# A change to a kernel

A Trainium2 kernel in raw Bass for eight cores. Each change is traced through the code before it is run; then its result is given, and at the end why.

## The inputs

From the reference program:

~~~python
kernel_name = 'mk_macaron_d1_jaxref_r8_2299a0'
~~~

The reference program's inputs, by name, type and shape, before any split over the cores:

~~~text
L0_attn_x: float32 [4, 1024, 128]
L0_attn_Wq: float32 [128, 128]
L0_attn_bq: float32 [128]
L0_attn_Wk: float32 [128, 128]
L0_attn_bk: float32 [128]
L0_attn_Wv: float32 [128, 128]
L0_attn_bv: float32 [128]
L0_attn_Wo: float32 [128, 128]
L0_attn_bo: float32 [128]
L0_ffn_Wg: float32 [128, 8]
L0_ffn_bg: float32 [8]
L0_ffn_W1: float32 [8, 128, 512]
L0_ffn_b1: float32 [8, 512]
L0_ffn_W2: float32 [8, 512, 128]
L0_ffn_b2: float32 [8, 128]
~~~

## The kernel

This version passes the check below. Parts that the changes do not touch are left out, as marked.

~~~python
from contextlib import ExitStack
import numpy as np
import concourse.bass as bass
import concourse.mybir as mybir
F32 = mybir.dt.float32
F32R = mybir.dt.float32r
U32 = mybir.dt.uint32
ALU = mybir.AluOpType
ACT = mybir.ActivationFunctionType
AX = mybir.AxisListType
P = 128
D = 128
B, S = 4, 1024
CORES = 8
CORES_PER_SEQ = CORES // B
OWN = S // CORES_PER_SEQ
TILES = S // P
EPS = 1e-5
E = 8
F = 512
HC = F // P
CH = 512
CT = CH // P
W_RING = 4
# ... lines 25 to 31 stand in the diff
BUSY_LOGITS = 2, 3
BUSY_TAIL = 4
BUSY = {("turn_xn",): 6, ("turn_max",): 1}
BUSY |= {("max", 1, n): 1 if n < 4 else 2 for n in range(8)}
BUSY_EARLY, BUSY_SCORES = 4, 4
BUSY_DEN = 13
OWN_FIRST = 1
UNIT = 2
LAG = 2
H, DH = 16, 8
HG = 4
G = H // HG
SLOT = P // HG
ROWS = SLOT // DH
# ... lines 46 to 48 left out
QT = OWN // P
# ... lines 50 to 60 left out
def wait(eng, sem, n):
    if n > 0:
        eng.wait_ge(sem, n)
# ... lines 64 to 76 left out
    def sem(self, name):
        return self.ctx.enter_context(self.nc.semaphore(f"{self.tag}_{name}"))
class Kept:
    def __init__(self, nc, ctx):
        k = Scope(nc, ctx, "kept")
        self.x_all = k.sb("x_all", [P, TILES * D])
        self.cst = k.sb("cst", [P, C_END])
        self.ident = self.cst[:, C_ID:C_ID + P]
        self.half_power = k.sb("half_power", [P, CT])
        self.w_hi = k.sb("w_hi", [P, E, 2 * F], F32R)
        self.w_lo = k.sb("w_lo", [P, E, 2 * F], F32R)
# ... lines 88 to 93 left out
        self.xn_t = self.turned[:, 0:2, :]
        halves = self.turned[:, :, :].rearrange("p (n a) (b s) -> p n (a b) s", n=2, b=2)
        self.xn_keys, self.own_keys = halves[:, 0], halves[:, 1]
        self.region = k.sb("region", [P, W_RING * 2 * F])
        self.raw = [self.region[:, 0:OWN], self.region[:, OWN:OWN + S]]
        self.xn_others = self.region[:, 3 * F:4 * F]
        self.att_w_raw = self.region[:, (W_RING // 2) * 2 * F:][:, 0:MATS * D].rearrange("p (m d) -> p m d", m=MATS)
        self.att_w = [k.sb(f"att_w_{p}", [P, MATS, D], F32R) for p in ("hi", "lo")]
        self.wo = k.sb("wo", [P, G, D])
        self.b_qk = k.sb("b_qk", [P, MATS])
        self.b_v = k.sb("b_v", [P, 1])
        self.wo_flat = k.sb("wo_flat", [P, D])
        self.b_o = k.sb("b_o", [P, D])
        self.rope = k.sb("rope", [P, 2, S])
        self.xn = k.sb("xn", [P, QT, D])
        self.att_stats = k.sb("att_stats", [P, QT, 6])
        self.att_mean_var = k.sb("att_mean_var", [P, QT, 2])
        self.att_var_eps = k.sb("att_var_eps", [P, QT])
        self.att_rstd = k.sb("att_rstd", [P, QT])
# ... lines 113 to 117 left out
        self.neg_max_part = k.sb("neg_max_part", [P, 2, QT, HG])
# ... lines 119 to 121 left out
        self.var_ready = k.sem("var_ready")
        self.rstd_ready = k.sem("rstd_ready")
        self.xn_ready = k.sem("xn_ready")
        self.xhi_ready = k.sem("xhi_ready")
        self.xlo_ready = k.sem("xlo_ready")
# ... lines 127 to 134 left out
def part(h):
    return slice(h * OWN, (h + 1) * OWN)
def att_statistics(dve, kept, h):
    base = 2 * QT * h
    for t in range(QT):
        at = slice(h * OWN + t * P, h * OWN + (t + 1) * P)
        dve.bn_stats(kept.att_stats[:, t, :], kept.x_all[:, at]).then_inc(kept.ln_step, 1)
    dve.wait_ge(kept.ln_step, base + QT)
    for t in range(QT):
        dve.bn_aggr(kept.att_mean_var[:, t, :], kept.att_stats[:, t, :]).then_inc(kept.ln_step, 1)
    dve.wait_ge(kept.ln_step, base + 2 * QT)
    dve.tensor_scalar(kept.att_var_eps[:, :], kept.att_mean_var[:, :, 1], EPS, None, ALU.add).then_inc(kept.var_ready, 1)
def att_root(pool, kept, h):
    pool.wait_ge(kept.var_ready, h + 1)
    pool.tensor_tensor(kept.att_rstd[:, :], kept.att_var_eps[:, :], kept.half_power[:, :], ALU.pow).then_inc(kept.rstd_ready, 1)
def att_normalise(dve, kept, h):
    dve.wait_ge(kept.rstd_ready, h + 1)
    for t in range(QT):
        at = slice(h * OWN + t * P, h * OWN + (t + 1) * P)
        dve.tensor_scalar(kept.xn[:, t, :], kept.x_all[:, at], kept.att_mean_var[:, t, 0:1],
                          kept.att_rstd[:, t:t + 1], ALU.subtract, ALU.mult).then_inc(kept.xn_ready, 1)
def project(pe, kept, out, m, h):
    if h == 1:
        return pe.matmul(out, kept.att_w_raw[:, m, :], kept.xn_others, start=True, stop=True)
    return three_pass(pe, out, [w[:, m, :] for w in kept.att_w], [kept.xn_t[:, p, part(h)] for p in range(2)], True, True)
def rotate(dve, kept, m, h, made, swapped, filled, read):
    a, b = kept.xn[:, :, :].rearrange("p t d -> p (t d)"), kept.raw[m][:, part(h)]
# ... lines 162 to 168 stand in the diff
    dve.tensor_tensor(high, a, b, ALU.add).then_inc(kept.high_ready[m], 1)
    dve.wait_ge(kept.high_ready[m], h + 1)
# ... lines 171 to 176 stand in the diff
def slot_rows(kept, n):
    return kept.cst[:, C_SLOT:C_SLOT + HG].unsqueeze(2).to_broadcast([P, HG, n])
def fill_spread(pool, kept):
    pool.memset(kept.spread[:, :].bitcast(F32), 0.0).then_inc(kept.spread_filled, 1)
    pool.wait_ge(kept.spread_filled, 1)
    out = kept.spread[:, ROWS:].rearrange("p (j c) -> p j c", j=HG)[:, :, 0:SLOT:ROWS]
    pool.tensor_copy(out, kept.ident[:, 0:HG * DH].rearrange("p (j d) -> p j d", j=HG)).then_inc(kept.spread_filled, 1)
def spread(kept, j, r):
    return kept.spread[:, j * P + ROWS - r:(j + 1) * P + ROWS - r]
def place_queries(sp, kept, out, g, done):
    rows = slice(g * P // ROWS, (g + 1) * P // ROWS)
    for r, p in enumerate((kept.high, kept.high, kept.low)):
        sp.dma_start(out[r::ROWS, :].bitcast(F32), p[QUERY][rows, :].bitcast(F32)).then_inc(done, 16)
def place_keys(sp, kept, out, g, j, h, done, low_waited=None):
    rows = slice((g * HG + j) * DH, (g * HG + j + 1) * DH)
    for r, p in ((0, kept.high), (2, kept.high), (1, kept.low)):
        if p is kept.low and low_waited is not None:
            sp.wait_ge(*low_waited)
        sp.dma_start(out[j * SLOT + r:(j + 1) * SLOT:ROWS, j, :].bitcast(F32),
                     p[KEY][rows, part(h)].bitcast(F32)).then_inc(done, 16)
def ffn_phase(nc, tag, kept, n_tokens, ffn, first, c_dram, out_dram):
    NCH = n_tokens // CH
    LAST = NCH * E - 1
    x_all, ident, w_hi, w_lo, xn_t = kept.x_all, kept.ident, kept.w_hi, kept.w_lo, kept.xn_t
    iota = kept.cst[:, C_IOTA:C_IOTA + CT * E].rearrange("p (t e) -> p t e", e=E)
    with ExitStack() as ctx:
        ph = Scope(nc, ctx, tag)
        if first:
            w_raw = kept.region[:, :].rearrange("p (r f) -> p r f", r=W_RING)
            b_rows = ph.sb("b_rows", [BIASES, P])
        h = ph.sb("h", [P, H_RING, HC, CH])
        h_hi = ph.sb("h_hi", [P, 2, HC, CH], F32R)
        h_lo = ph.sb("h_lo", [P, 2, HC, CH], F32R)
        y_part = ph.sb("y_part", [P, 2, CH])
        y_sum = ph.sb("y_sum", [P, NCH, CH])
        stats = ph.sb("stats", [P, CT, 6])
        mean_var = ph.sb("mean_var", [P, CT, 2])
        var_eps = ph.sb("var_eps", [P, CT])
        rstd = ph.sb("rstd", [P, CT])
        xn = kept.xn
        xn_whole = ph.sb("xn_whole", [P, CH])
# ... lines 218 to 229 left out
        numerator = ph.sb("numerator", [P, CT, E])
        comb = ph.sb("comb", [P, CT, E])
        last_weight = ph.sb("last_weight", [P, CT])
        c_rows = ph.sb("c_rows", [E, CH])
        c_wide = ph.sb("c_wide", [P, C_RING, CH])
        h_ps = ph.psum("h_ps", [P, HC, CH])
        y_ps = ph.psum("y_ps", [P, 2, CH])
        t_ps = ph.psum("t_ps", [P, CH])
        g_bank = ph.psum("g_bank", [P, CH])
        y_last = y_part[:, LAST % 2, :]
        def last_ps(t):
            return h_ps[:, t, 0:P]
        def own_pair(n):
            return h_ps[:, 2 * n:2 * n + 2, :]
# ... lines 244 to 250 stand in the diff
        w_high = ph.sem("w_high")
        w_high_act = ph.sem("w_high_act")
        w_split = ph.sem("w_split")
        dve_step = ph.sem("dve_step")
        var_ready = ph.sem("var_ready")
        rstd_ready = ph.sem("rstd_ready")
        xn_ready = ph.sem("xn_ready")
        t_filled = ph.sem("t_filled")
        t_drained = ph.sem("t_drained")
        xhi_ready = ph.sem("xhi_ready")
        xlo_ready = ph.sem("xlo_ready")
        g_filled = ph.sem("g_filled")
        shift_ready = ph.sem("shift_ready")
        logit_read = ph.sem("logit_read")
        exp_ready = ph.sem("exp_ready")
        comb_ready = ph.sem("comb_ready")
        h_filled = ph.sem("h_filled")
        gelu_done = ph.sem("gelu_done")
        c_stored = ph.sem("c_stored")
        c_copied = [ph.sem(f"c_copied{s}") for s in range(C_RING)]
        y_taken = ph.sem("y_taken")
        y_turned = ph.sem("y_turned")
        sums_added = ph.sem("sums_added")
        half_ready = ph.sem("half_ready")
        hi_ready = ph.sem("hi_ready")
        lo_ready = ph.sem("lo_ready")
        w2_done = ph.sem("w2_done")
        y_scaled = ph.sem("y_scaled")
        y_added = ph.sem("y_added")
# ... lines 280 to 285 stand in the diff
            swapped_filled = ph.sem("swapped_filled")
            bias_filled = ph.sem("bias_filled")
            bias_added = ph.sem("bias_added")
            own_max_filled = ph.sem("own_max_filled")
            own_max_read = ph.sem("own_max_read")
        LOADS = 4
        FILLED = 4 * first
        t_uses = [("xn", -1)] + [("gate", -1)] * (not first)
        for k in range(NCH):
            more = k + 1 < NCH
            t_uses += [("xn", k)] * more + [("gate", k)] * more + [("y", k)] * more
        t_uses += [("att_xn", NCH), ("att_key", NCH), ("att_query", NCH)] * first + [("y", NCH - 1)]
        def t_use(what, k):
            return t_uses.index((what, k))
        UNITS = HC // UNIT
        def unit(n):
            return slice(n * UNIT, (n + 1) * UNIT)
# ... lines 303 to 313 stand in the diff
            def store_rows(k):
                if first and k == 0:
                    sp.wait_ge(gate_taken, 1)
                else:
                    sp.wait_ge(t_drained, t_use("gate", k - 1) + 1)
                sp.dma_start(c_dram[k], c_rows[:, :]).then_inc(c_stored, 16)
                sp.wait_ge(c_stored, 16 * (k + 1))
            def widen(i):
                k, e = divmod(i, E)
                if i >= C_RING:
# ... lines 324 to 346 stand in the diff
                            widen(i)
                sp.dma_start(kept.b_qk[:, :], ffn["b_qk"]).then_inc(kept.att_loaded, 16)
                sp.dma_start(kept.rope[:, :, :], ffn["rope"].rearrange("p (m s) -> p m s", m=2)).then_inc(kept.att_loaded, 16)
                sp.dma_start(kept.b_v[:, :], ffn["b_v"].rearrange("(d o) -> d o", o=1)).then_inc(kept.att_loaded, 16)
                sp.dma_start(kept.wo_flat[:, :], ffn["Wo"]).then_inc(kept.att_loaded, 16)
# ... lines 352 to 358 stand in the diff
                        store_rows(i // E)
                    widen(i)
                sp.wait_ge(kept.first_filled, 2)
                sp.wait_ge(kept.low_ready[KEY], 1)
                for j in range(HG):
                    if j == 1:
                        sp.wait_ge(kept.low_ready[QUERY], 1)
                        place_queries(sp, kept, kept.first_query, 0, kept.query_placed[0])
                    place_keys(sp, kept, kept.own_keys, 0, j, 0, kept.own_placed[j])
            else:
                store_rows(0)
# ... lines 370 to 376 stand in the diff
        def _(pool):
            if first:
                pool.memset(kept.wo[:, :, :], 0.0).then_inc(filled, 1)
                pool.memset(kept.half_power[:, :], -0.5).then_inc(filled, 1)
                pool.memset(kept.e_base[:, :, :], float(np.e)).then_inc(filled, 1)
                pool.memset(kept.ones_row[:, :], 1.0).then_inc(filled, 1)
# ... lines 383 to 390 stand in the diff
            root(0)
            if first:
                pool.wait_ge(constants_loaded, 16)
                fill_spread(pool, kept)
            exponential(0)
            for k in range(1, NCH):
                root(k)
                exponential(k)
            if first:
                att_root(pool, kept, 0)
        @block.vector
        def _(dve):
            steps = [0]
            def step(ins):
                ins.then_inc(dve_step, 1)
                steps[0] += 1
# ... lines 407 to 422 stand in the diff
                dve.wait_ge(xhi_ready, k + 1)
                dve.wait_ge(t_drained, t_use("xn", k - 1) + 1)
                dve.tensor_tensor(xn_t[:, 1, tokens(k)], xn_whole[:, :], xn_t[:, 0, tokens(k)].bitcast(F32),
                                  ALU.subtract).then_inc(xlo_ready, 1)
            def wide(ap, n=E):
                return ap.unsqueeze(2).to_broadcast([P, CT, n])
            def gate_shift(k):
                dve.wait_ge(g_filled, k + 1)
                for t in range(CT):
                    step(dve.max(top[:, t, :], g_ps[:, t, :]))
                settled()
                dve.tensor_tensor(shifted[:, :, 0:E], g_ps[:, :, :], wide(top[:, :, 0]), ALU.subtract).then_inc(shift_ready, 1)
                dve.tensor_tensor(shifted[:, :, E], top[:, :, 1], top[:, :, 0], ALU.subtract).then_inc(shift_ready, 1)
            def gate_places(k):
                for t in range(CT):
                    step(dve.max_index(top_at[:, t, :], top[:, t, :], g_ps[:, t, :]))
                settled()
                dve.tensor_copy(top_atf[:, :, :], top_at[:, :, 0:2]).then_inc(logit_read, 1)
                dve.wait_ge(logit_read, k + 1)
                step(dve.tensor_tensor(hit[:, :, :, :], iota.unsqueeze(2).to_broadcast([P, CT, 2, E]),
                                       top_atf[:, :, :].unsqueeze(3).to_broadcast([P, CT, 2, E]), ALU.is_equal))
            def gate_weights(k):
                dve.wait_ge(exp_ready, k + 1)
                settled()
                step(dve.tensor_reduce(e_sum[:, :], e_logit[:, :, 0:E], AX.X, ALU.add))
                step(dve.tensor_scalar(e_two[:, :], e_logit[:, :, E], 1.0, None, ALU.add))
                step(dve.tensor_tensor(second_part[:, :, :], hit[:, :, 1, :], wide(e_logit[:, :, E]), ALU.mult))
                settled()
                step(dve.scalar_tensor_tensor(denominator[:, :], e_sum[:, :], 1e-8, e_two[:, :], ALU.mult, ALU.add))
                step(dve.tensor_tensor(numerator[:, :, :], hit[:, :, 0, :], second_part[:, :, :], ALU.add))
                settled()
                step(dve.reciprocal(reciprocal[:, :], denominator[:, :]))
                settled()
# ... lines 456 to 460 left out
            def scale_result(i):
# ... lines 462 to 465 left out
                dve.scalar_tensor_tensor(out, y_ps[:, i % 2, :], kept.b_col[:, E * HC + e:E * HC + e + 1],
                                         c_wide[:, i % C_RING, :], ALU.add, ALU.mult).then_inc(y_scaled, 1)
            def sum_result(i):
                k, e = divmod(i, E)
                if e == 0:
                    return
                dve.wait_ge(y_scaled, i + 1)
                wait(dve, y_added, added(i - 1))
                dve.tensor_tensor(y_sum[:, k, :], y_sum[:, k, :], y_part[:, i % 2, :], ALU.add).then_inc(y_added, 1)
            def hidden_low(i, n):
                dve.wait_ge(hi_ready, UNITS * i + (n + 1))
                wait(dve, w2_done, i - 1)
                c = unit(n)
                dve.tensor_tensor(h_lo[:, i % 2, c], h[:, i % H_RING, c], h_hi[:, i % 2, c].bitcast(F32),
                                  ALU.subtract).then_inc(lo_ready, 1)
            def add_result(k):
# ... lines 482 to 513 stand in the diff
                for e in range(E):
                    i = k * E + e
                    if i > LAG:
                        scale_result(i - LAG - 1)
                    if not first_chunk and e == LAG:
                        sum_result(i - LAG - 1)
                    if first and last and e == 5:
                        dve.wait_ge(kept.xhi_ready, 1)
                        dve.tensor_tensor(xn_t[:, 1, part(0)], t_ps[:, :], xn_t[:, 0, part(0)].bitcast(F32),
                                          ALU.subtract).then_inc(t_drained, 1)
                    if not last and e == 0:
                        if first:
                            dve.wait_ge(x_rest, 16)
                        layernorm_stats(k + 1)
                    if not last and e == 1:
                        layernorm_apply(k + 1)
# ... lines 530 to 541 left out
                    if not first_chunk and e == 2:
                        add_result(k - 1)
                        if first and last:
                            dve.wait_ge(t_drained, t_use("y", k - 1) + 1)
                            att_statistics(dve, kept, 0)
                    if first and last and e == 3:
                        att_normalise(dve, kept, 0)
                        dve.wait_ge(bias_filled, 1)
                        dve.tensor_tensor(kept.b_o[:, :], kept.b_o[:, :], g_bank[:, 0:D], ALU.add).then_inc(bias_added, 1)
                    if first and last and e in (5, 6):
                        m, what = ((KEY, "att_key"), (QUERY, "att_query"))[e - 5]
                        n = t_use(what, NCH) + 1
# ... lines 554 to 560 left out
                    if first and first_chunk and e + SPLIT_AHEAD < E:
                        split(e + SPLIT_AHEAD)
                    if first and first_chunk and e + SPLIT_AHEAD == E:
                        dve.tensor_copy(kept.own_keys, slot_rows(kept, OWN)).then_inc(kept.first_filled, 1)
                        last_rows = ident.rearrange("p (j d r) -> p j d r", j=HG, r=ROWS)[:, :, :, ROWS - 1]
                        dve.tensor_reduce(kept.max_rows[:, :], last_rows, AX.X, ALU.add).then_inc(kept.max_rows_filled, 1)
# ... lines 567 to 586 left out
            def add_tiles():
                k = NCH - 1
                dve.wait_ge(t_filled, t_use("y", k) + 1)
                dve.tensor_tensor(x_all[:, tokens(k)], x_all[:, tokens(k)], t_ps[:, :], ALU.add).then_inc(sums_added, 1)
                dve.wait_ge(sums_added, 1)
                dve.wait_ge(half_ready, 1)
                for t in range(CT):
                    at = slice(k * CH + t * P, k * CH + (t + 1) * P)
                    dve.wait_ge(y_turned, t + 1)
                    ins = dve.scalar_tensor_tensor(x_all[:, at], last_ps(t), last_weight[:, t:t + 1], x_all[:, at], ALU.mult, ALU.add)
# ... lines 597 to 600 left out
        def _(act):
            def transposed_high(k, n):
                act.wait_ge(t_filled, n + 1)
                act.activation(xn_t[:, 0, tokens(k)], t_ps[:, :], ACT.Copy).then_inc(xhi_ready, 1)
                wait(act, xlo_ready, k)
# ... lines 606 to 615 left out
            def gelu(k, e, n):
                i = k * E + e
                if i >= H_RING:
                    act.wait_ge(lo_ready, UNITS * (i - H_RING) + n + 1)
                for c in range(n * UNIT, (n + 1) * UNIT):
                    act.wait_ge(h_filled, first + HC * i + (c + 1))
                    act.activation(h[:, i % H_RING, c, :], h_ps[:, c, :], ACT.Gelu_apprx_tanh,
                                   bias=kept.b_col[:, e * HC + c:e * HC + c + 1]).then_inc(gelu_done, 1)
            def hidden_high(i, n):
                act.wait_ge(gelu_done, HC * i + (n + 1) * UNIT)
                wait(act, w2_done, i - 1)
                act.activation(h_hi[:, i % 2, unit(n)], h[:, i % H_RING, unit(n)], ACT.Copy).then_inc(hi_ready, 1)
            def weights_high(e):
                act.wait_ge(w_loaded[e % W_RING], 32)
# ... lines 630 to 644 stand in the diff
                    i = k * E + e
                    if not last and e == 3:
# ... lines 647 to 652 stand in the diff
                        if i > 0:
                            hidden_high(i - 1, n)
                        if first_chunk and (e, n) == (GATE_AT + 1, int(first)):
                            gate_out(0, t_use("gate", -1) if not first else None)
                        if not last and (e, n) == (E - 1, UNITS - 1):
                            gate_out(k + 1, t_use("gate", k))
            bodies(body)
            for n in range(UNITS):
                hidden_high(LAST, n)
            act.wait_ge(w2_done, LAST + 1)
            act.wait_ge(y_added, added(LAST - 2))
            for t in range(CT):
                at = slice(t * P, (t + 1) * P)
                act.activation(y_last[:, at], y_ps[:, LAST % 2, at], ACT.Identity,
                               bias=kept.b_col[:, E * HC + E - 1:E * HC + E]).then_inc(y_taken, 1)
        @block.tensor
        def _(pe):
# ... lines 670 to 674 left out
            def turn_xn(k, n):
                def tile(t):
                    pe.wait_ge(xn_ready, CT * k + t + 1)
                    return pe.transpose(t_ps[:, t * P:(t + 1) * P], xn[:, t, :], ident)
                turn(n, tile)
            def logit_bias(k):
                wait(pe, logit_read, k)
                pe.matmul(g_ps[:, :, :], kept.ones_row[:, :], kept.bg_row[:, :].unsqueeze(1).to_broadcast([1, CT, E]),
                          start=True, stop=False)
            def logits(k, n):
                pe.wait_ge(t_drained, n + 1)
                for t in range(CT):
                    ins = pe.matmul(g_ps[:, t, :], xn_whole[:, t * P:(t + 1) * P], kept.wg[:, :], start=False, stop=t == CT - 1)
                ins.then_inc(g_filled, 1)
# ... lines 689 to 695 left out
                turn(n, lambda t: pe.transpose(t_ps[0:E, t * P:(t + 1) * P], comb[:, t, :], ident))
            def turn_result(k):
                pe.wait_ge(y_added, added(k * E + E - 1 - (k == NCH - 1)))
                turn(t_use("y", k), lambda t: pe.transpose(t_ps[:, t * P:(t + 1) * P], y_sum[:, k, t * P:(t + 1) * P], ident))
            def first_product(k, e):
                i = k * E + e
                def block(c, passes):
                    at = slice(c * P, (c + 1) * P)
                    return three_pass(pe, h_ps[:, c, :], [w_hi[:, e, at], w_lo[:, e, at]],
                                      [xn_t[:, p, tokens(k)] for p in range(2)], True, True, passes)
                if i == 0:
                    if first:
                        pe.wait_ge(w_high, 1)
                    pe.wait_ge(xhi_ready, 1)
# ... lines 710 to 734 stand in the diff
            def second_product(i):
                e = i % E
                wait(pe, y_scaled, i - 1)
                for c in range(HC):
                    if c % UNIT == 0:
                        pe.wait_ge(lo_ready, UNITS * i + c // UNIT + 1)
                    at = slice(F + c * P, F + (c + 1) * P)
                    ins = three_pass(pe, y_ps[:, i % 2, :], [w_hi[:, e, at], w_lo[:, e, at]],
                                     [h_hi[:, i % 2, c, :], h_lo[:, i % 2, c, :]], c == 0, c == HC - 1)
                ins.then_inc(w2_done, 1)
            if first:
                pe.wait_ge(filled, FILLED)
                keep_busy(pe, h_ps[:, 0, :], kept.wo[:, 0, :], kept.wo[:, :, :].rearrange("p t c -> p (t c)"), BUSY_FFN[0])
                pe.wait_ge(constants_loaded, 16)
                turn_xn(0, t_use("xn", -1))
                keep_busy(pe, h_ps[:, 0, :], kept.wo[:, 0, :], kept.wo[:, :, :].rearrange("p t c -> p (t c)"), BUSY_LOGITS[0])
            else:
                logit_bias(0)
                keep_busy(pe, h_ps[:, HC - 1, :], kept.w_hi[:, 0, 0:P], kept.w_hi[:, 0, 0:CH], BUSY_FFN[1])
                turn_xn(0, t_use("xn", -1))
                keep_busy(pe, h_ps[:, 0, :], kept.w_hi[:, 0, 0:P], kept.w_hi[:, 0, 0:CH], BUSY_LOGITS[1])
            def body(k, first_chunk, last):
# ... lines 757 to 763 stand in the diff
                    if not last and e == E - 1:
                        turn_gate(k + 1, t_use("gate", k))
                    if not first_chunk and e == LAG:
                        turn_result(k - 1)
                    if first and last and e == 4:
                        pe.wait_ge(kept.xn_ready, QT)
                        turn(t_use("att_xn", NCH), lambda t: pe.transpose(t_ps[:, t * P:(t + 1) * P], kept.xn[:, t, :], ident))
                    if first and last and e == 2:
                        pe.wait_ge(kept.att_loaded, 16 * ATT_LOADS)
                        pe.wait_ge(logit_read, NCH)
                        pe.matmul(g_bank[:, 0:D], kept.b_v[:, :].to_broadcast([P, P]), kept.wo_flat[:, :], start=True,
                                  stop=True).then_inc(bias_filled, 1)
                    if first and last and e in (5, 6):
                        m, what = ((KEY, "att_key"), (QUERY, "att_query"))[e - 5]
                        pe.wait_ge(kept.att_w_split, 2)
                        pe.wait_ge(bias_added, 1)
                        pe.wait_ge(t_drained, t_use(what, NCH))
# ... lines 781 to 784 left out
                    if not first and e == GATE_AT + 1:
                        turn_gate(0, t_use("gate", -1))
# ... lines 787 to 793 left out
                    if not last and e == 2:
                        turn_xn(k + 1, t_use("xn", k))
                    if not last and e == 3:
                        logit_bias(k + 1)
                        logits(k + 1, t_use("xn", k))
            def own_maximum(n):
                if n == 0:
                    pe.wait_ge(kept.query_placed[0], 16 * PARTS)
                    pe.wait_ge(gelu_done, HC * NCH * E)
                    pe.wait_ge(kept.own_placed[0], 16 * PARTS)
                for q in (2 * n, 2 * n + 1):
                    ins = pe.matmul(h_ps[:, q, :], kept.first_query[:, q * P:(q + 1) * P], kept.own_keys[:, 0, :],
# ... lines 806 to 819 left out
            if first:
                keep_busy(pe, y_ps[:, 0, :], kept.w_hi[:, 0, 0:P], kept.w_hi[:, 0, 0:CH], BUSY_TAIL)
def attention_phase(nc, tag, kept):
    x_all, ident = kept.x_all, kept.ident
    with ExitStack() as ctx:
        ph = Scope(nc, ctx, tag)
# ... lines 826 to 834 left out
        neg_max = ph.sb("neg_max", [P, QT, HG])
        max_cols = ph.sb("max_cols", [P, QT, P])
# ... lines 837 to 847 left out
        filled = ph.sem("filled")
# ... lines 849 to 870 left out
        UNITS = HG * QT * 2
# ... lines 872 to 874 left out
        def unit(u):
            j, rest = divmod(u, 2 * QT)
            return j, rest // 2, rest % 2
        PAIRS_OF_MAX = HG * QT // 2
# ... lines 879 to 889 left out
        def start_count(u):
            if u == ("values",):
                return readers["values"]
            return sum(readers.get(v[0], 1) for v in start[:start.index(u) + 1] if start_slot[v] == start_slot[u])
# ... lines 894 to 927 left out
        def out_tile(s, q):
            return ring_ps[:, q, 0:D] if s == G - 1 else ring_ps[:, RING - 1, q * D:(q + 1) * D]
        block = ctx.enter_context(nc.Block())
        @block.sync
        def _(sp):
# ... lines 933 to 937 left out
            for j in range(HG):
                rows = slice((HG + j) * DH, (HG + j + 1) * DH)
                for r, p in enumerate((kept.high, kept.low, kept.high)):
                    sp.dma_start(both[j * SLOT + r:(j + 1) * SLOT:ROWS, :, j, :].bitcast(F32),
                                 p[KEY][rows, :].bitcast(F32).rearrange("p (h s) -> p h s", h=2)).then_inc(key_placed[j], 16)
# ... lines 943 to 962 left out
        def _(pool):
            pool.memset(query[1][:, :].bitcast(F32), 0.0).then_inc(query_filled, 1)
            att_root(pool, kept, 1)
            pool.wait_ge(kept.xn_ready, 2 * QT)
            for h in range(2):
                at = slice(h * QT, (h + 1) * QT)
                pool.memset(value[:, at, :, :], 0.0).then_inc(value_filled, 1)
                pool.wait_ge(value_filled, 2 * h + 1)
                pool.memset(value[:, at, :, SUM_ROW:SUM_ROW + 1], 1.0).then_inc(value_filled, 1)
            pool.memset(max_cols[:, :, :], 0.0).then_inc(filled, 1)
# ... lines 973 to 983 left out
            x = x_all[:, part(0)].rearrange("p (t d) -> p t d", d=D)
            pool.tensor_tensor(x, x, kept.b_o[:, :].unsqueeze(1).to_broadcast([P, QT, D]), ALU.add).then_inc(bo_added, 1)
# ... lines 986 to 989 left out
        def _(dve):
            def start_maximum(h, n):
                u = ("max", h, n)
                j, q = divmod(2 * n, QT)
# ... lines 994 to 1011 left out
            def queries_with_max(t, bank, drained):
                dve.tensor_tensor(query_max[:, t % 2, :], query[t % 2][:, :].bitcast(F32), bank, ALU.add).then_inc(drained, 1)
# ... lines 1014 to 1044 left out
            dve.wait_ge(filled, 1)
# ... lines 1046 to 1053 left out
            def add_output(bank, done):
                dve.wait_ge(bo_added, 1)
                dve.tensor_tensor(x_all[:, part(0)], x_all[:, part(0)], bank, ALU.add).then_inc(done, 1)
# ... lines 1057 to 1077 left out
            tiles = [slice(q * P, (q + 1) * P) for q in range(QT)]
            for at in tiles:
                dve.tensor_tensor(head_sum[:, s % 2, at], o_ps[:, at], den_back[:, at], ALU.mult).then_inc(head_scaled, 1)
            dve.wait_ge(out_added, 1)
            for q, at in enumerate(tiles):
                dve.wait_ge(out_done, q + 2)
                dve.tensor_tensor(x_all[:, at], x_all[:, at], out_tile(s, q), ALU.add).then_inc(out_added, 1)
        @block.scalar
        def _(act):
# ... lines 1087 to 1098 left out
            def take_values(h):
# ... lines 1100 to 1102 left out
                act.activation(value[:, h * QT:(h + 1) * QT, :, 0::ROWS],
                               start_banks(u)[:, h, :].rearrange("p (t h d) -> p t h d", t=QT, h=H), ACT.Copy).then_inc(start_drained(u), 1)
# ... lines 1105 to 1113 left out
            for g in range(G):
                for p in range(POS):
# ... lines 1116 to 1122 left out
                    else:
                        heads = slice(pair * PAIR, (pair + 1) * PAIR)
# ... lines 1125 to 1130 left out
        def _(pe):
            def busy(out, n):
                keep_busy(pe, out, kept.w_hi[:, 0, 0:P], kept.w_hi[:, 0, 0:OWN], n)
            def make(u):
# ... lines 1135 to 1137 left out
                if u[0] == "turn_xn":
                    pe.wait_ge(kept.xn_ready, 2 * QT)
                    for t in range(QT):
                        ins = pe.transpose(first[:, t * P:(t + 1) * P], kept.xn[:, t, :], ident)
# ... lines 1142 to 1145 left out
                elif u[0] == "place":
# ... lines 1147 to 1149 left out
                    for j in heads:
                        for r in (0, 2):
                            pe.matmul((first, second)[j % 2], spread(kept, j, r), kept.high[KEY][:, part(1)], start=r == 0, stop=False)
                    pe.wait_ge(kept.low_ready[KEY], 2)
                    for j in heads:
                        ins = pe.matmul((first, second)[j % 2], spread(kept, j, 1), kept.low[KEY][:, part(1)], start=False, stop=True)
                elif u[0] == "max":
                    j, q = divmod(2 * u[2], QT)
# ... lines 1158 to 1165 left out
                elif u[0] == "turn_max":
                    pe.wait_ge(max_ready, 1)
                    for q in range(QT):
                        ins = pe.transpose(first[:, q * P:(q + 1) * P], max_cols[:, q, :], ident)
                ins.then_inc(pro_filled, 1)
            def value_tile(n):
                h, t = divmod(n, QT)
                u = ("values",)
                out = start_banks(("values",))[:, h, t * D:(t + 1) * D]
                at = slice(n * P, (n + 1) * P)
                if h == 1:
                    ins = pe.matmul(out, kept.xn_others[:, t * P:(t + 1) * P], kept.att_w_raw[:, VALUE, :], start=True, stop=True)
                else:
                    ins = three_pass(pe, out, [kept.xn_t[:, p, at] for p in range(2)], [w[:, VALUE, :] for w in kept.att_w], True, True)
                if t == QT - 1:
# ... lines 1181 to 1191 left out
            def turn_max(t):
# ... lines 1193 to 1195 left out
                for q in range(QT):
# ... lines 1197 to 1204 left out
            def score(g, p, n):
# ... lines 1206 to 1220 left out
                pe.matmul(out, keys[g % len(keys)][k // QT][:, pair * PAIR + n, k % QT * P:(k % QT + 1) * P], query_max[:, g % 2, :],
# ... lines 1222 to 1230 left out
            def packed_outputs():
                for done in packed_done:
                    pe.wait_ge(done, 16)
                for q in range(QT):
# ... lines 1235 to 1237 left out
            def last_outputs():
                s = G - 1
                for q in range(QT):
# ... lines 1241 to 1243 left out
            for u in start[:-1]:
# ... lines 1245 to 1247 left out
                if u[0:2] == ("max", 1) and u[2] < QT:
                    value_tile(QT + u[2])
# ... lines 1250 to 1277 left out
def program(nc, a, out):
    with ExitStack() as ctx:
        kept = Kept(nc, ctx)
        c_dram = [nc.dram_tensor(f"combine_weights{n}", (E, CH), F32, kind="Internal").ap() for n in range(3)]
# ... lines 1282 to 1293 left out
def rotary_table(order):
# ... lines 1295 to 1298 left out
    table = np.stack((np.cos(angle), sign * np.sin(angle)), axis=1)
    return np.tile(table, (H, 1, 1)).reshape(P, 2 * S).astype(np.float32)
def shared_arrays(inputs):
    a = {n: np.ascontiguousarray(inputs["L0_ffn_" + n]) for n in ("Wg", "bg", "W1", "b1", "W2", "b2")}
    swapped = np.arange(D) ^ 1
# ... lines 1304 to 1306 left out
    a["b_qk"] = np.stack((q, k, q[swapped], k[swapped], v), axis=1)
# ... lines 1308 to 1312 left out
def core_arrays(x, core):
    order = token_order(core)
    return {"x": np.ascontiguousarray(x[core // CORES_PER_SEQ][order]), "rope": rotary_table(order)}
def kernel(**inputs):
# ... lines 1317 to 1324 left out
    out = nc.dram_tensor("out_0", (OWN, D), F32, kind="ExternalOutput").ap()
    program(nc, args, out)
    r = run_bass_kernel_spmd(nc, [{f"in_{n}": v for n, v in a.items()} for a in arrays], core_ids=list(range(CORES)))
    return np.concatenate([r.results[core]["out_0"] for core in range(CORES)]).reshape(B, S, D)
~~~

## The check

Each version is built for the chip and then run in the instruction-level simulator with its race detector on. The run must end, and the outputs must be finite and agree with the reference within bounds. A version can fail by a data race, a semaphore race, a deadlock, NaN or inf, wrong values, a read of memory that it has not written, or a refusal by the build. The simulator fills memory that was never written with NaN and refuses most reads of bytes that still belong to an earlier tile.

## Change 1, to the kernel above

~~~diff
--- before.py
+++ after.py
@@ -25,7 +25,7 @@
 H_RING = 2
 C_RING = 4
 SPLIT_AHEAD = 3
-SPLIT_BY_ACT = 1,
+SPLIT_BY_ACT = 2,
 GATE_AT = 1
 BIASES = E * HC + E
 BUSY_FFN = 4, 12
@@ -162,7 +162,7 @@
     high = kept.high[m][:, part(h)]
     for table, (out, bank, w) in enumerate(((a, made, m), (b, swapped, m + 2))):
         dve.wait_ge(*filled[table])
-        dve.scalar_tensor_tensor(out, bank, kept.b_qk[:, w:w + 1], kept.rope[:, table, part(h)],
+        dve.scalar_tensor_tensor(by_tile(out), by_tile(bank), kept.b_qk[:, w:w + 1], turn_table(kept, table, h),
                                  ALU.add, ALU.mult).then_inc(read[table][0], 1)
     for sem, n in read:
         dve.wait_ge(sem, n)
@@ -171,6 +171,10 @@
     dve.tensor_tensor(b, a, b, ALU.add).then_inc(kept.sum_ready[m], 1)
     dve.wait_ge(kept.sum_ready[m], h + 1)
     dve.tensor_tensor(kept.low[m][:, part(h)], b, high.bitcast(F32), ALU.subtract).then_inc(kept.low_ready[m], 1)
+def turn_table(kept, table, h):
+    return kept.rope[:, table, part(h)].rearrange("p (s t) -> p t s", t=QT)
+def by_tile(ap):
+    return ap.rearrange("p (t s) -> p t s", t=QT)
 def keep_busy(pe, out, left, right, n):
     for _ in range(n):
         pe.matmul(out, left, right, start=True, stop=True)
@@ -244,7 +248,7 @@
         g_ps = g_bank[:, 0:CT * E].rearrange("p (t e) -> p t e", e=E)
         loaded = ph.sem("loaded")
         constants_loaded = ph.sem("constants_loaded")
-        x_first = ph.sem("x_first")
+        x_first = [ph.sem(f"x_first{n}") for n in range(2 * first)]
         x_rest = ph.sem("x_rest")
         w_loaded = [ph.sem(f"w_loaded{r}") for r in range(W_RING)]
         filled = ph.sem("filled")
@@ -280,6 +284,7 @@
         stored = ph.sem("stored")
         b_ready = ph.sem("b_ready")
         if first:
+            w1_first = ph.sem("w1_first")
             gate_turned = ph.sem("gate_turned")
             gate_taken = ph.sem("gate_taken")
             swapped_read = ph.sem("swapped_read")
@@ -303,11 +308,29 @@
         def added(i):
             k, e = divmod(i, E)
             return k * (E - 1) + e
+        def half(n):
+            return range(n * CT // 2, (n + 1) * CT // 2)
+        def columns(n):
+            return slice(n * CT // 2, (n + 1) * CT // 2)
         def tokens(k):
             return slice(k * CH, (k + 1) * CH)
         def bodies(body):
             for k in range(NCH):
                 body(k, first_chunk=k == 0, last=k == NCH - 1)
+        def load_x(eng, n):
+            rows = ffn["x"][0:CH, :].rearrange("(p t) d -> p t d", p=P)
+            eng.dma_start(x_all[:, 0:CH].rearrange("p (t d) -> p t d", d=D)[:, columns(n), :],
+                          rows[:, columns(n), :]).then_inc(x_first[n], 16)
+        def load_w1(eng, e):
+            eng.dma_start(w_raw[:, e % W_RING, 0:F], ffn["W1"][e]).then_inc(w1_first if e == 0 else w_loaded[e % W_RING], 16)
+        def load_w2(eng, e):
+            eng.dma_start(w_raw[:, e % W_RING, F:2 * F].rearrange("p (c d) -> p c d", d=D),
+                          ffn["W2"][e].rearrange("(c p) d -> p c d", p=P)).then_inc(w_loaded[e % W_RING], 16)
+        def w_count(e):
+            return 32 * (e // W_RING + 1) - 16 * (e % W_RING == 0)
+        def split_count(e):
+            return (3, 2)[e] if e < 2 else e + 2
+        W1_PART, W2_PART, BOTH = slice(0, F), slice(F, 2 * F), slice(0, 2 * F)
         block = ctx.enter_context(nc.Block())
         @block.sync
         def _(sp):
@@ -324,23 +347,24 @@
                     sp.wait_ge(y_scaled, i - C_RING + 1)
                 sp.dma_start(c_wide[:, i % C_RING, :], c_dram[k][e, :].partition_broadcast(P)).then_inc(c_copied[i % C_RING], 16)
             if first:
-                sp.dma_start(x_all[:, 0:CH].rearrange("p (t d) -> p t d", d=D),
-                             ffn["x"][0:CH, :].rearrange("(t p) d -> p t d", p=P)).then_inc(x_first, 16)
+                load_x(sp, 0)
                 sp.dma_start(kept.cst[:, :], ffn["constants"]).then_inc(constants_loaded, 16)
                 for e in range(E):
                     if e >= W_RING:
-                        sp.wait_ge(w_split, e - W_RING + 1)
-                    sp.dma_start(w_raw[:, e % W_RING, 0:F], ffn["W1"][e]).then_inc(w_loaded[e % W_RING], 16)
-                    sp.dma_start(w_raw[:, e % W_RING, F:2 * F].rearrange("p (c d) -> p c d", d=D),
-                                 ffn["W2"][e].rearrange("(c p) d -> p c d", p=P)).then_inc(w_loaded[e % W_RING], 16)
+                        sp.wait_ge(w_split, split_count(e - W_RING))
+                    if e > 0:
+                        load_w1(sp, e)
+                        load_w2(sp, e)
                     if e == 0:
                         sp.dma_start(b_rows[0:E * HC, :], ffn["b1"].rearrange("e (c p) -> (e c) p", p=P)).then_inc(loaded, 16)
                         sp.dma_start(b_rows[E * HC:BIASES, :], ffn["b2"]).then_inc(loaded, 16)
                         sp.dma_start(kept.bg_row[:, :], ffn["bg"].rearrange("(o e) -> o e", o=1)).then_inc(loaded, 16)
                         sp.dma_start(kept.wg[:, :], ffn["Wg"]).then_inc(loaded, 16)
+                    if e == 1:
+                        load_w2(sp, 0)
                     if e == 2:
                         sp.dma_start(x_all[:, CH:].rearrange("p (t d) -> p t d", d=D),
-                                     ffn["x"][CH:, :].rearrange("(t p) d -> p t d", p=P)).then_inc(x_rest, 16)
+                                     ffn["x"][CH:, :].rearrange("(p t) d -> p t d", p=P)).then_inc(x_rest, 16)
                     if e == E - 3:
                         store_rows(0)
                         for i in range(C_RING):
@@ -352,7 +376,7 @@
                 sp.dma_start(kept.b_o[:, :], ffn["b_o"].partition_broadcast(P)).then_inc(kept.att_loaded, 16)
                 for g in range(G):
                     sp.dma_start(kept.wo[0::ROWS, g, :], ffn["Wo"][g * P // G:(g + 1) * P // G, :]).then_inc(kept.att_loaded, 16)
-                sp.wait_ge(w_split, E)
+                sp.wait_ge(w_split, split_count(E - 1))
                 sp.dma_start(kept.att_w_raw, ffn["W"].rearrange("m d n -> d m n")).then_inc(kept.att_loaded, 16)
                 for i in range(C_RING, NCH * E):
                     if i % E == 0:
@@ -370,7 +394,7 @@
                 for i in range(E):
                     widen(i)
                 sp.wait_ge(t_drained, t_use("y", 0) + 1)
-                sp.dma_start(out_dram.rearrange("(t p) d -> p t d", p=P),
+                sp.dma_start(out_dram.rearrange("(p t) d -> p t d", p=P),
                              x_all[:, tokens(0)].rearrange("p (t d) -> p t d", d=D)).then_inc(stored, 16)
                 sp.wait_ge(stored, 16)
         @block.gpsimd
@@ -383,8 +407,10 @@
                 pool.memset(kept.first_query[:, :].bitcast(F32), 0.0).then_inc(kept.first_filled, 1)
                 pool.wait_ge(filled, FILLED)
             def root(k):
-                pool.wait_ge(var_ready, k + 1)
-                pool.tensor_tensor(rstd[:, :], var_eps[:, :], kept.half_power[:, :], ALU.pow).then_inc(rstd_ready, 1)
+                for n in range(2):
+                    pool.wait_ge(var_ready, 2 * k + n + 1)
+                    pool.tensor_tensor(rstd[:, columns(n)], var_eps[:, columns(n)], kept.half_power[:, columns(n)],
+                                       ALU.pow).then_inc(rstd_ready, 1)
             def exponential(k):
                 pool.wait_ge(shift_ready, 2 * (k + 1))
                 pool.tensor_tensor(e_logit[:, :, :], kept.e_base[:, :, :], shifted[:, :, :], ALU.pow).then_inc(exp_ready, 1)
@@ -407,16 +433,20 @@
             def settled():
                 dve.wait_ge(dve_step, steps[0])
             def layernorm_stats(k):
+                for n in range(2):
+                    if first and k == 0:
+                        dve.wait_ge(x_first[n], 16)
+                    for t in half(n):
+                        step(dve.bn_stats(stats[:, t, :], x_all[:, k * CH + t * P:k * CH + (t + 1) * P]))
+                    settled()
+                    for t in half(n):
+                        step(dve.bn_aggr(mean_var[:, t, :], stats[:, t, :]))
+                    settled()
+                    dve.tensor_scalar(var_eps[:, columns(n)], mean_var[:, columns(n), 1], EPS, None, ALU.add).then_inc(var_ready, 1)
+            def layernorm_apply(k):
                 for t in range(CT):
-                    step(dve.bn_stats(stats[:, t, :], x_all[:, k * CH + t * P:k * CH + (t + 1) * P]))
-                settled()
-                for t in range(CT):
-                    step(dve.bn_aggr(mean_var[:, t, :], stats[:, t, :]))
-                settled()
-                dve.tensor_scalar(var_eps[:, :], mean_var[:, :, 1], EPS, None, ALU.add).then_inc(var_ready, 1)
-            def layernorm_apply(k):
-                dve.wait_ge(rstd_ready, k + 1)
-                for t in range(CT):
+                    if t in (half(0)[0], half(1)[0]):
+                        dve.wait_ge(rstd_ready, 2 * k + 1 + t // (CT // 2))
                     dve.tensor_scalar(xn[:, t, :], x_all[:, k * CH + t * P:k * CH + (t + 1) * P], mean_var[:, t, 0:1],
                                       rstd[:, t:t + 1], ALU.subtract, ALU.mult).then_inc(xn_ready, 1)
             def transposed_low(k):
@@ -482,32 +512,35 @@
                 n = t_use("y", k)
                 dve.wait_ge(t_filled, n + 1)
                 dve.tensor_tensor(x_all[:, tokens(k)], x_all[:, tokens(k)], t_ps[:, :], ALU.add).then_inc(t_drained, 1)
-            def split_high(e):
-                dve.wait_ge(w_loaded[e % W_RING], 32 * (e // W_RING + 1))
-                dve.tensor_copy(w_hi[:, e, :], w_raw[:, e % W_RING, :]).then_inc(w_high, 1)
+            highs = [0]
+            def split_high(e, at):
+                dve.tensor_copy(w_hi[:, e, at], w_raw[:, e % W_RING, at]).then_inc(w_high, 1)
+                highs[0] += 1
             def split(e):
-                if e not in SPLIT_BY_ACT:
-                    split_high(e)
-                split_low(e)
-            def split_low(e):
                 if e in SPLIT_BY_ACT:
                     dve.wait_ge(w_high_act, SPLIT_BY_ACT.index(e) + 1)
                 else:
-                    dve.wait_ge(w_high, sum(n not in SPLIT_BY_ACT for n in range(e + 1)))
-                dve.tensor_tensor(w_lo[:, e, :], w_raw[:, e % W_RING, :], w_hi[:, e, :].bitcast(F32),
+                    dve.wait_ge(w_loaded[e % W_RING], w_count(e))
+                    split_high(e, BOTH)
+                split_low(e, BOTH)
+            def split_low(e, at):
+                dve.wait_ge(w_high, highs[0])
+                dve.tensor_tensor(w_lo[:, e, at], w_raw[:, e % W_RING, at], w_hi[:, e, at].bitcast(F32),
                                   ALU.subtract).then_inc(w_split, 1)
-            if first:
-                dve.wait_ge(x_first, 16)
             layernorm_stats(0)
             layernorm_apply(0)
             if first:
-                split_high(0)
+                dve.wait_ge(w1_first, 16)
+                split_high(0, W1_PART)
+                split_low(0, W1_PART)
             transposed_low(0)
             if first:
-                split_low(0)
+                split(1)
+                dve.wait_ge(w_loaded[0], w_count(0))
+                split_high(0, W2_PART)
+                split_low(0, W2_PART)
             gate_shift(0)
             if first:
-                split(1)
                 split(2)
             gate_places(0)
             def body(k, first_chunk, last):
@@ -630,15 +663,15 @@
                 act.activation(w_hi[:, e, :], w_raw[:, e, :], ACT.Copy).then_inc(w_high_act, 1)
             def load_gelu_table():
                 act.activation(spare[:, :], kept.ones_row[0:1, 0:1], ACT.Gelu_apprx_tanh)
-            if not first:
-                load_gelu_table()
+            if first:
+                load_x(act, 1)
+                load_w1(act, 0)
+                act.wait_ge(filled, FILLED)
+            load_gelu_table()
             transposed_high(0, t_use("xn", -1))
             if first:
                 act.wait_ge(h_filled, 1)
                 act.activation(kept.b_col[:, :], y_ps[:, 1, 0:BIASES], ACT.Copy).then_inc(b_ready, 1)
-                act.wait_ge(filled, FILLED)
-                load_gelu_table()
-                weights_high(1)
                 act.wait_ge(b_ready, 1)
             def body(k, first_chunk, last):
                 for e in range(E):
@@ -647,6 +680,8 @@
                         transposed_high(k + 1, t_use("xn", k))
                     for n in range(UNITS):
                         gelu(k, e, n)
+                        if first and i == 0 and n == 0:
+                            weights_high(2)
                         if first and last and (e, n) == (4, UNITS - 1):
                             act.wait_ge(t_filled, t_use("att_xn", NCH) + 1)
                             act.activation(xn_t[:, 0, part(0)], t_ps[:, :], ACT.Copy).then_inc(kept.xhi_ready, 1)
@@ -710,25 +745,21 @@
                     for c in range(HC):
                         block(c, range(1))
                     if first:
-                        turn_biases()
-                        logit_bias(0)
-                    logits(0, t_use("xn", -1))
-                    if first:
-                        pe.wait_ge(xlo_ready, 1)
-                        for c in range(HC):
-                            pe.matmul(h_ps[:, c, :], w_hi[:, e, c * P:(c + 1) * P], xn_t[:, 1, tokens(k)], start=False, stop=False)
                         pe.wait_ge(w_split, 1)
-                        for c in range(HC):
-                            pe.matmul(h_ps[:, c, :], w_lo[:, e, c * P:(c + 1) * P], xn_t[:, 0, tokens(k)], start=False,
-                                      stop=True).then_inc(h_filled, 1)
-                        return
+                    else:
+                        logits(0, t_use("xn", -1))
                     for c in range(HC):
                         block(c, range(1, 2))
+                    if first:
+                        turn_biases()
                     pe.wait_ge(xlo_ready, 1)
                 for c in range(HC):
                     if i > 0:
                         pe.wait_ge(gelu_done, HC * i + (c + 1 - HC))
                     block(c, range(2, 3) if i == 0 else range(3)).then_inc(h_filled, 1)
+                if first and i == 0:
+                    logit_bias(0)
+                    logits(0, t_use("xn", -1))
             def turn_biases():
                 pe.wait_ge(loaded, 16 * LOADS)
                 pe.transpose(y_ps[:, 1, 0:BIASES], b_rows[:, :], ident[0:BIASES, 0:BIASES]).then_inc(h_filled, 1)
@@ -757,7 +788,7 @@
                 for e in range(E):
                     i = k * E + e
                     if first and first_chunk and e > 0:
-                        pe.wait_ge(w_split, e + 1)
+                        pe.wait_ge(w_split, split_count(e))
                     if not first_chunk and e == 0:
                         pe.wait_ge(xlo_ready, k + 1)
                     first_product(k, e)
~~~

### Trace

1. Hunks in diff order.
   - `SPLIT_BY_ACT` becomes `(2,)`.
   - `rotate` goes through `by_tile` and `turn_table`.
   - `x_first` becomes a list, `w1_first` is new.
   - Helpers: `half`, `columns`, `load_x`, `load_w1`, `load_w2`, `w_count`, `split_count`.
   - SP loads are reordered; x and output use `(p t)`.
   - Pool `root` and DVE layernorm run in halves, touching `var_ready` and `rstd_ready`.
   - Expert 0 splits into W1 and W2 parts (`w_high`, `w_split`).
   - ACT issues two DMAs, loads the gelu table early, and runs `weights_high(2)` after the first gelu unit.
   - PE `first_product` for i = 0 is reordered (`h_ps`, `y_ps[:, 1]`, `g_bank`); the body waits on `split_count(e)`.

2. Token order. `"(p t) d -> p t d"` over 512 rows puts row 4p+t in x_all column block t, partition p. After the transpose, column t*128+p of a chunk is token 4p+t. Does the rope agree? `rearrange("p (s t) -> p t s", t=QT)` with QT = 512/128 = 4 gives element (t, s) = rope column 4s+t, and `by_tile(bank)` element (t, s) is column t*128+s. They match: column 1 of tile 2 is token 6 in both. Half 1 uses `ffn["x"][CH:]` in the same form with `part(1)`. The final store uses `(p t)` on the same columns. Gate rows, `c_wide` and sums share the column order, and the printed softmax work names no other position table, so the order is consistent end to end.

3. Operands of `rotate`. `a` is `kept.xn` flattened to [128, 512], and `b` is `raw[m][:, part(h)]`, also [128, 512]. Both become [128, 4, 128], as does the rope view, stepped by 4 elements. One input is the bank, the other is in SBUF. The Trainium skill's PSUM page limits VectorE to one PSUM tensor input, and the rope is the SBUF one. Legal.

4. x loading. `columns(0)` = 0:2 and `columns(1)` = 2:4, so SP writes x_all columns 0:256 and ACT writes 256:512, under separate semaphores. `dve.wait_ge(x_first[n], 16)` stands before `bn_stats` of t in `half(n)`. Half 1 is waited on before `layernorm_apply(0)` too, as stats run first. `range(2 * first)` is empty in the other phase, where the guard `first and k == 0` skips the wait.

5. Layernorm counts. Chunk 0 raises `var_ready` to 1, then 2; chunk 1 to 3, then 4. `root(k)` waits 2k+n+1: 1, 2, 3, 4. `rstd_ready` rises likewise. Apply waits at t = 0 for 2k+1 and at t = 2 for 2k+1+1. Can chunk 1 overwrite `var_eps` while Pool reads chunk 0? Apply(0) has waited for `rstd_ready` 2, and stats(1) follows it on DVE. Half 1's `var_eps` columns are disjoint from those Pool reads for half 0. `settled()` separates `bn_stats`, `bn_aggr` and the add. Closed.

6. Split counts. DVE order:
   - W1 of expert 0: `w_high` 1, `w_split` 1.
   - `transposed_low(0)`.
   - `split(1)`: `w_count(1)` = 32; `w_high` 2, `w_split` 2.
   - W2 of expert 0: `w_count(0)` = 16; `w_high` 3, `w_split` 3.
   - `gate_shift(0)`, then `split(2)`: `w_split` 4.
   - `split(3)` to `split(7)`: 5 to 9.

   `split_count` gives 3, 2, 4, 5, ..., 9, which fits each expert. `highs[0]` is 1, 2, 3 at those lows, and remains 3 at `split(2)`, where `w_high_act` 1 orders ACT's write of `w_hi[:, 2]`.

7. Load counts. `w_loaded[0]` gets 16 from W2 of expert 0 and 32 from expert 4; `w_count(4)` = 64-16 = 48. Could expert 4's increments meet the wait for 16? SP issues them after `w_split` reaches `split_count(0)` = 3, which follows that wait and both lows of slot 0. W1 of expert 0 counts on `w1_first`, one DMA, wait 16. The other slots get 32 then 64. Slot 1 reload waits 2, slot 2 waits 4, slot 3 waits 5. The attention weights overwrite part of the second half of `region` after `split_count(7)` = 9. No ambiguous count.

8. PE at i = 0. It waits `w_high` 1 (W1 high only) and `xhi_ready`; pass 0 reads `w_hi[:, 0, 0:512]` at most. Then `w_split` 1 covers the low of W1, and pass 1 runs. Is pass 1 the weight-low pass? `three_pass` is left out, but the unmodified other phase runs `range(1, 2)` ahead of `xlo_ready`, and its last pass after it, so pass 1 does not need x low. `turn_biases` waits `loaded` 64 and increments `h_filled` to 1; pass 2 then gives 2 to 5. ACT waits 1 for the biases and `first + c + 1` for gelu: 2 and 3 in unit 0. The tensor-engine page of the Trainium skill states matmuls start and complete in program order, so the biases count first. `logit_bias(0)` comes after the `loaded` wait that covers `bg_row` and `wg`; `logits` keeps its `t_drained` wait.

9. Is W2 of expert 0 read before it is split? Body e = 1 waits only `w_split` 2, e = 2 waits 4. The call of `second_product` is in left-out lines, but DVE scales result i-LAG-1 at trip i with `LAG = 2`, which fits product i-2 being issued at trip i, after 4. The verdict does not rest on guessing otherwise.

10. Deadlock. `split(2)` on DVE needs ACT's `weights_high(2)`, which follows gelu unit 0, which needs `h_filled` 3. PE reaches that with `w_split` 1, `xlo_ready` and `loaded`, all before `split(2)` on DVE. `gate_shift(0)` needs `logits`, which has no gelu wait ahead of it at i = 0. SP does not block until e = 4, needing `w_split` 3, produced before `gate_shift`. At e = 5 SP waits `gate_taken`, produced by ACT around e = 2; that needs `w_split` 5, not experts 6 or 7. No cycle.

11. ACT start. Its two DMAs precede `filled` 4, which Pool's four memsets supply, so `ones_row` is written before `load_gelu_table`. `b_ready` is still waited on before gelu. `weights_high(2)` waits `w_loaded[2]` 32; the slot's next load waits `w_split` 4, after ACT's read.

12. No fault found. The riskiest new access is PE's use of expert 0's W2 half, closed by `pe.wait_ge(w_split, split_count(e))` being 4 at e = 2. Next is the permuted rope, closed by the matching 4s+t index. The forecast is a pass, with small doubt for the unseen `second_product` call.

Verdict before the run: it passes the check (chance of passing: 88 in 100).

### Result

The version passed the check.

## Why change 1 passed

A near version failed with a semaphore race:

~~~text
SemaphoreRace: SP (I-67) increments semaphore 128:ffn1_w_loaded0 from 16 to 32 and is not ordered after DVE (I-203)'s wait for it >= 16, which can be met by SP (I-60) (incremented it to 16) and also by this update: on hardware the wait may pass after either.
~~~

From that version to this one:

~~~diff
--- before.py
+++ after.py
@@ -330,5 +330,5 @@
             return 32 * (e // W_RING + 1) - 16 * (e % W_RING == 0)
         def split_count(e):
-            return e + 2
+            return (3, 2)[e] if e < 2 else e + 2
         W1_PART, W2_PART, BOTH = slice(0, F), slice(F, 2 * F), slice(0, 2 * F)
         block = ctx.enter_context(nc.Block())
~~~

Slot 0 is the place most easily broken. Expert 0's W2 load and expert 4's two loads all increment `w_loaded[0]`, while W1 of expert 0 counts on `w1_first`. DVE waits `w_count(0)` = 16 only for the W2 half, after `split(1)`.

DVE raises `w_split` to 1 with the W1 low, 2 with `split(1)` and 3 with the W2 low. At e = 4 SP waits `sp.wait_ge(w_split, split_count(e - W_RING))`. With `(3, 2)[e] if e < 2 else e + 2` that is 3, which DVE reaches only after its wait for 16 and both lows of slot 0. So expert 4's increments, 16 to 32 and 32 to 48, come after that wait.

In the near version `e + 2` made `split_count(0)` 2, the count of `split(1)`. SP could then issue expert 4's W1 load before DVE's wait. The message says this: the step from 16 to 32 is not ordered after DVE's wait for >= 16. I-60 is likely expert 0's W2 load and I-67 expert 4's W1 load. Expert 4's W2 load could also overwrite the unsplit W2 half; no run shows that.

The message faults an increment that may also meet a wait and is not ordered after it; one ordered after the increments that the wait counted would be safe too.

On a chip. No chip run of this version is shown, and a pass in the simulator leaves that open.

The trace in hindsight. The forecast was right. Step 7 decided it, asking whether expert 4's increments could meet the wait for 16 and closing it with `split_count(0)` = 3; step 6 supplied the counts.

Step 8 infers what pass 1 reads, since `three_pass` is left out. Step 9 infers when `second_product` is called. Step 10 places `gate_taken` around e = 2, although its increment is in left-out lines. The pass supports all three in the simulator but shows none of them line by line.

To carry over. When a ring slot's first load is split into parts that are consumed out of expert order, recount the semaphore value that frees the slot. Check that it follows the consumer's last wait on the load semaphore that the reload will increment, or the increments which that wait counts.
